# A change to a kernel

A Trainium2 kernel in raw Bass. Each change is traced through the code before it is run; then its result is given, and at the end why.

## The inputs

The reference program's inputs, by name, type and shape:

~~~text
x: float32 [6250, 256]
src: int32 [106250]
dst: int32 [106250]
edge_weight: float32 [106250]
L0_gnn_weight: float32 [256, 256]
L0_gnn_bias: float32 [256]
L1_gnn_W: float32 [256, 256]
L1_gnn_b: float32 [256]
L1_gnn_mag_w: float32 [1, 256]
L1_gnn_mag_b: float32 [1]
L1_gnn_attn_w: float32 [1, 512]
L2_gnn_W: float32 [256, 256]
L2_gnn_a: float32 [1, 512]
L3_gnn_w_neigh: float32 [256, 256]
L3_gnn_w_self: float32 [256, 256]
L3_gnn_b_self: float32 [256]
~~~

## The kernel

This version passes the check below. Parts that the changes do not touch are left out, as marked.

~~~python
from contextlib import ExitStack
import concourse.bass as bass
from concourse import mybir
P = 128
F32 = mybir.dt.float32
BF16 = mybir.dt.bfloat16
I32 = mybir.dt.int32
ALU = mybir.AluOpType
ACT = mybir.ActivationFunctionType
AX = mybir.AxisListType
N, D, E = 6250, 256, 106250
NB = -(-N // P)
TAIL = N - (NB - 1) * P
ET = -(-E // P)
EC = -(-ET // P)
W = D + 3
AUX, AUX2, AUX3 = D, D + 1, D + 2
RING = 16
HALF = RING // 2
S_REAL = ET + NB - 1
ITERS = -(-S_REAL // RING)
S = ITERS * RING
assert S - S_REAL <= 1
SH = S // 2
UN = 7
assert ITERS % 2 == 1
assert NB % UN == 0 and SH <= 512 and TAIL > 96
OUTER = NB // UN
ACC_BANKS = 4
SLOTS = 40
GR = 20
NG = S // GR
TURNS = S // SLOTS
BATCH = 5
HOTS = 10
CMP = 10
SUBS = GR // BATCH
OWN = 4
BIG = 2e30
LATE = 17
HALVES = ((0, 28), (28, NB))
BY_DVE = 5
# ... lines 43 to 49 stand in the diff
NG0 = S // GR0
SLOTS0 = 3 * GR0
B0 = GR0 // 2
HOTS0 = 8
X2_ACT = 3 * UN
LAND = 4
assert S % GR0 == 0 and SLOTS0 * W <= NB * D and 4 * OWN <= SLOTS
FAR = 1 << 20
MIN_NORM, LN_EPS = 1e-15, 1e-5
CLIP = 0.99999988079071044921875
MAX_BALL = 1.0 - 1e-5
LAYERS = 4
def gnn_program(nc, x, src, dst, edge_weight, w0, bias0, w1, b1, mag_w, mag_b, attn_w, w2, a2,
                w_neigh, w_self, b_self, out):
    with ExitStack() as ctx:
        def sb(name, shape, dt=F32):
            return ctx.enter_context(nc.sbuf_tensor(name, shape, dt))
        sems = {}
        def sem(name):
            if name not in sems:
                sems[name] = ctx.enter_context(nc.semaphore(name))
            return sems[name]
        X = sb("X", [P, NB, D])
        H = sb("H", [P, NB, W])
        A = sb("A", [P, NB, W])
        G = sb("G", [P, RING, W])
        onehot = sb("onehot", [P, RING, P])
        plain = sb("plain", [P, RING, P], BF16)
        src_tab = sb("src_tab", [P, S], I32)
        dst_tab = sb("dst_tab", [P, S])
        w_tab = sb("w_tab", [P, S])
        misc = sb("misc", [P, S])
        block_tab = misc[64:65, 0:S].bitcast(I32)
        same_tab = sb("same_tab", [P, S])
        bias_s = misc[32:33, 0:D]
        ones_row = misc[32:33, D:D + P]
        iota_b = sb("iota_b", [P, P], BF16)
        iota_node = sb("iota_node", [P, P])
        iota_part = sb("iota_part", [P, 1])
        ident = sb("ident", [P, P])
        wT = {n: sb(n, [P, 2, w]) for n, w in (("w0T", D + 1), ("w1T", W), ("w2T", D + 2), ("wnT", D), ("wsT", D))}
        zero_col = sb("zero_col", [P, 1])
        wide_rows = sb("wide_rows", [P, 4, D])
        wide = {n: wide_rows[:, j, :] for j, n in enumerate(("mag", "at_s", "at_t", "bb"))}
        wide["a_src"], wide["a_dst"] = wide["mag"], wide["at_s"]
        mag_b_col = sb("mag_b_col", [P, 1])
        bias_1 = wide_rows[:, 0:2, :].rearrange("p j d -> p (j d)")[:, 0:W]
        u_parts = wide["bb"].bitcast(BF16)
        vT = onehot[:, :, :].rearrange("p k e -> p (k e)")[:, 0:UN * D].rearrange("p (k d) -> p k d", k=UN)
        junk = G[:, 0:UN, 0:D]
        square_out = plain[:, 0:8, :].bitcast(F32).rearrange("p k e -> p (k e)").rearrange("p (k d) -> p k d", k=2)
# ... lines 101 to 122 left out
        def col(name):
            if name not in ncol:
                ncol[name] = len(ncol)
                assert len(ncol) <= 36
            return cols[:, ncol[name], :]
# ... lines 128 to 130 left out
        a_flat = A[:, :, :].rearrange("p b w -> p (b w)")
# ... lines 132 to 152 left out
        hots = onehot[:, 0:HOTS, :]
        spare = onehot[:, HOTS:, :].rearrange("p k e -> p (k e)")
# ... lines 155 to 223 left out
        FULL = (ET - 1) // P
        WHOLE = ET - 1 - FULL * P
        REST = E - (ET - 1) * P
# ... lines 227 to 235 left out
        def part_of(t, c):
            return t[:, c * UN:c * UN + UN]
        def sweep(eng, chain, step, then=None):
            with eng.Fori(0, OUTER) as i:
# ... lines 240 to 242 left out
            chain.n += OUTER
# ... lines 244 to 267 left out
        def _(sp):
            def rows_in(name, dram, t):
                sp.dma_start(t[:, 0:FULL, :], dram[0:FULL * P * P].rearrange("(c p e) -> p c e", c=FULL, p=P)).then_inc(sem("edges_in"), 16)
                sp.dma_start(t[0:WHOLE, FULL, :], dram[FULL * P * P:(ET - 1) * P].rearrange("(p e) -> p e", e=P)).then_inc(sem("edges_in"), 16)
                sp.dma_start(t[WHOLE:WHOLE + 1, FULL, 0:REST], dram[(ET - 1) * P:E].rearrange("(p e) -> p e", p=1)).then_inc(sem("edges_in"), 16)
# ... lines 273 to 276 left out
            last_of = dst[P - 1:P - 1 + (ET - 2) * P + 1:P]
            with nc.allow_non_contiguous_dma(reason="one number of each tile"):
                sp.dma_start(prev_i[1:P, 0:1], last_of[0:P - 1].rearrange("(p c) -> p c", c=1)).then_inc(sem("edges_in"), 16)
                for c in range(1, EC):
                    n = min(P, ET - c * P)
# ... lines 282 to 290 left out
            with nc.allow_non_contiguous_dma(reason="a column"):
                sp.dma_start(wT["w1T"][:, :, AUX:AUX + 1], mag_w.rearrange("o (c p) -> p c o", p=P)).then_inc(sem("vectors_in"), 16)
# ... lines 293 to 317 left out
            def x_back(q):
                sp.wait_ge(sem("x_kept"), 16 * OUTER * (q + 1))
                for c in (OUTER - 1, *range(OUTER - 1)):
                    if c + 1 < OUTER:
                        slots = min(SLOTS, -(-(c + 1) * UN * D // W))
                        sp.wait_ge(sem("used"), SLOTS + (q + 2) * S - SLOTS + (slots if c + 2 < OUTER else SLOTS))
# ... lines 324 to 337 left out
            for c in range(OUTER):
                keep_x(0, c)
            for c in range(OUTER):
# ... lines 341 to 352 left out
            for c in range(OUTER):
# ... lines 354 to 357 left out
            for c in range(OUTER - 2, OUTER):
# ... lines 359 to 361 left out
            for c in range(OUTER):
# ... lines 363 to 367 left out
            store_part(OUTER - 1)
            sp.wait_ge(sem("x_kept"), 16 * 3 * OUTER)
            for c in range(OUTER):
# ... lines 371 to 374 left out
            for c in range(OUTER - 1):
# ... lines 376 to 378 left out
            c = (OUTER - 1) * UN
# ... lines 380 to 382 left out
            sp.wait_ge(sem("out_stored"), 16 * (OUTER + 1))
        @block.gpsimd
        def _(pool):
# ... lines 386 to 398 left out
            def gathers(q):
                pool.wait_ge(sem("x_kept"), 16 * OUTER * (q + 1))
# ... lines 401 to 407 left out
            pool.memset(A[:, :, :], 0.0).then_inc(sem("sums_zero"), 1)
            pool.wait_ge(sem("table_stored"), 16 * OUTER)
            gathers_layer0()
            for q in range(3):
                pool.wait_ge(sem("table_stored"), 16 * OUTER * (q + 2))
                gathers(q)
        @block.tensor
        def _(pe):
# ... lines 416 to 442 left out
            def turn(n, source, b):
# ... lines 444 to 451 left out
                for c in range(2):
                    ins = pe.transpose(turned[j % 4][:, c * P:c * P + P], source[:, b, c * P:c * P + P], ident[:, :])
# ... lines 454 to 462 left out
            def transform(n, source, weight, width):
                for b in range(NB + 1):
                    if b < NB:
                        turn(n, source, b)
# ... lines 467 to 484 left out
            def sum_step(q, i, k):
# ... lines 486 to 491 left out
                pe.matmul(psum[:, k % ACC_BANKS, 0:W], hots[:, k % HOTS, :], ring[:, k, :],
# ... lines 493 to 582 left out
            def plain_sums():
                pe.wait_ge(sem("table_stored"), 16 * 4 * OUTER)
# ... lines 585 to 593 left out
            transform(0, A, wT["w0T"], D + 1)
# ... lines 595 to 599 left out
            transform(3, A, wT["wnT"], D)
        @block.scalar
        def _(act):
            chain = Chain(act, "act_step")
            def func(out_, in_, f, **kw):
                kw.setdefault("bias", zero_col[:, 0:1])
                return act.activation(out_, in_, f, **kw)
# ... lines 607 to 623 left out
                if f >= 2:
                    act.wait_ge(sem("own_row"), (f - 1) * B0)
                act.copy(oht[:, f % 2, :, :].rearrange("p k e -> p (k e)"),
                         hot_n[:, f % 2, :, :].rearrange("p k e -> p (k e)")).then_inc(sem("hot_f"), 1)
            def edge_roots(g):
                act.wait_ge(sem("sn2"), g + 1)
                func(en("sn"), en("sn2"), ACT.Sqrt).then_inc(sem("sn"), 1)
            def edge_logs(g):
                act.wait_ge(sem("sn_clipped"), g + 1)
                func(en("ln_p"), en("clip"), ACT.Ln, bias=tiny[:, 1:2])
                func(en("ln_m"), en("clip"), ACT.Ln, bias=tiny[:, 1:2], scale=-1.0).then_inc(sem("logs"), 1)
            def weighted_layer0():
                for g in range(-3, NG0):
                    for k in range(GR0):
                        if g >= 0:
                            if k == 0:
                                act.wait_ge(sem("coefs"), g + 1)
                            weigh0(g * GR0 + k)
                        if k == 4 and 0 <= g + 2 < NG0:
                            own_hots(2 * (g + 2) + 1)
                        if k == 8 and 0 <= g + 1 < NG0:
                            edge_roots(g + 1)
                        if k == 12 and 0 <= g + 1 < NG0:
                            edge_logs(g + 1)
                        if k == 15 and g + 3 < NG0:
                            own_hots(2 * (g + 3))
            def group_coefs(q, i, h):
                act.wait_ge(sem("z_ready"), i * 2 + (q * NG + h + 1))
                func(cg[h % 2], zg[h % 2], ACT.Exp).then_inc(sem("coef_ready"), 1)
                if q == 0:
                    func(fade, fall, ACT.Exp, bias=zero_col[0:1, 0:1]).then_inc(sem("fade"), 1)
                act.wait_ge(sem("coef_ready"), i * 2 + (q * NG + h + 3))
            def weigh(q, i, t):
                if t % CMP == 0:
                    act.wait_ge(sem("equal_in"), i * (SLOTS // CMP) + (q * (S // CMP) + t // CMP + 1))
                act.wait_ge(sem("used"), i * SLOTS + (SLOTS + (q + 1) * S + t + 1 - HOTS))
                func(hots[:, t % HOTS, :], equal[:, t % GR, :], ACT.Identity,
                     scale=cg[t // GR][:, t % GR:t % GR + 1]).then_inc(sem("hot_w"), 1)
            def dst_rows_in(i, first):
                act.wait_ge(sem("hot_t"), i * (2 * SUBS) + (first + 1))
                act.sem_inc(sem("act_go"), 1)
                m = first % 2
# ... lines 666 to 671 stand in the diff
                    func(H[:, b, 0:D], A[:, b, 0:D], ACT.Relu, scale=col("t1")[:, b:b + 1]).then_inc(sem("elu_in"), 1)
                if b:
                    act.wait_ge(sem("elu_in"), b)
                    func(H[:, b - 1, 0:D], H[:, b - 1, 0:D], ACT.Exp, scale=-1.0).then_inc(sem("elu_exp"), 1)
            def weighted(q):
                if q == 1:
                    act.wait_ge(sem("table_stored"), 16 * 3 * OUTER)
                    for first in range(SUBS):
                        dst_rows_in(0, first)
                group_coefs(q, 0, 0)
                def turn(i, last):
                    for h in range(2):
                        for k in range(GR):
# ... lines 685 to 690 stand in the diff
                            group_coefs(q, i, h + 1)
                for i in range(TURNS):
                    turn(i, i == TURNS - 1)
            def rstd(n):
                act.wait_ge(sem("var_ready"), n + 1)
                func(col("std"), mv[:, :, 1], ACT.Sqrt, bias=tiny[:, 0:1]).then_inc(sem("std_ready"), 1)
            def norm_first(b):
                func(H[:, b, 0:D], X[:, b, :], ACT.Relu, bias=col("nmr")[:, b:b + 1],
                     scale=col("rstd")[:, b:b + 1]).then_inc(sem("normed_first"), 1)
            def square_first(b):
                act.wait_ge(sem("normed_first"), b + 1)
                if b >= UN:
                    act.wait_ge(sem("x2_act"), b - UN + 1)
                func(vT[:, b % UN, :], H[:, b, 0:D], ACT.Square, accum_out=H[:, b, AUX2:AUX2 + 1]).then_inc(sem("x2_act"), 1)
            def root_part(n, c):
                act.wait_ge(sem("var_part"), (n - 1) * OUTER + c + 1)
                func(part_of(col("std"), c), mv[:, c * UN:c * UN + UN, 1], ACT.Sqrt, bias=tiny[:, 0:1]).then_inc(sem("std_part"), 1)
            def norm_block(n, b):
                if b % UN == 0:
# ... lines 710 to 719 stand in the diff
                for b in range(NB + 3):
                    if b < NB:
                        norm_block(n, b)
                    if 0 < b <= NB:
                        keep_turned(n, b - 1)
                    if squares and b > 2:
                        act.wait_ge(sem("product_kept"), n * NB + b + 2)
                        square_block(H[:, b - 3, 0:D], "mm", b - 3, 3 * NB + b - 3)
                    if b < NB and b % UN == 3 and b // UN + 1 < OUTER:
                        root_part(n, b // UN + 1)
            rstd(0)
            act.wait_ge(sem("rstd_ready"), 1)
            act.wait_ge(sem("tables_summed"), 1)
            for b in range(FREE):
                norm_first(b)
            for b in range(UN):
                square_first(b)
            act.wait_ge(sem("rows_kept"), 1)
            for b in range(FREE, NB):
                norm_first(b)
            for b in range(UN, X2_ACT):
                square_first(b)
            def asked(n):
                act.wait_ge(sem("arg_ready"), n)
            asked(1)
            func(tiny[:, 3:4], tiny[:, 2:3], ACT.Sqrt).then_inc(sem("value_ready"), 1)
            asked(2)
            func(tiny[:, 4:5], tiny[:, 3:4], ACT.Tanh).then_inc(sem("value_ready"), 1)
            weighted_layer0()
            def roots(n, h, *pairs):
                asked(n)
                for out_, in_ in pairs:
                    ins = func(half(out_, h), half(in_, h), ACT.Sqrt)
                ins.then_inc(sem("value_ready"), 1)
            def logs(n, h):
                asked(n)
                func(half("ln_p", h), half("f1", h), ACT.Ln, bias=tiny[:, 1:2])
                func(half("ln_m", h), half("f1", h), ACT.Ln, bias=tiny[:, 1:2], scale=-1.0).then_inc(sem("value_ready"), 1)
            def tanhs(n, h, out_, in_):
                asked(n)
                func(half(out_, h), half(in_, h), ACT.Tanh).then_inc(sem("value_ready"), 1)
            for b in range(NB):
                act.wait_ge(sem("mixed"), b + 1)
                square_block(A[:, b, 0:D], "aa", b, b)
# ... lines 764 to 768 left out
            for b in range(NB + 1):
                if b < NB:
                    act.wait_ge(sem("mixed"), NB + b + 1)
                    square_block(A[:, b, 0:D], "vv", b, NB + b)
                if b:
                    keep_turned(0, b - 1)
                if b == 4:
                    tanhs(6, 1, "f0", "f0")
                if b == 31:
                    roots(7, 0, ("f0", "f0"), ("f2", "f2"))
                if b == 35:
                    logs(8, 0)
                if b == 40:
                    tanhs(9, 0, "f3", "f3")
            roots(10, 1, ("f0", "f0"), ("f2", "f2"))
            for b in range(NB + 1):
                if b < NB:
                    act.wait_ge(sem("mixed"), 2 * NB + b + 1)
                    func(H[:, b, 0:D], A[:, b, 0:D], ACT.Relu).then_inc(sem("cut"), 1)
                if b:
                    act.wait_ge(sem("cut"), b)
                    square_block(H[:, b - 1, 0:D], "rr", b - 1, 2 * NB + b - 1)
                if b == 3:
                    logs(11, 1)
                if b == 8:
                    tanhs(12, 1, "f3", "f3")
                if b == 29:
                    roots(13, 0, ("f0", "f0"), ("f3", "rr"))
                if b == 33:
                    logs(14, 0)
                if b == 38:
                    tanhs(15, 0, "f1", "f0")
            roots(16, 1, ("f0", "f0"), ("f3", "rr"))
            logs(17, 1)
            root_part(1, 0)
            tanhs(18, 1, "f1", "f0")
            norm_and_turn(1, squares=True)
            asked(19)
            func(col("f0"), col("f0"), ACT.Sqrt)
            func(col("mag"), H[:, :, AUX], ACT.Sigmoid, bias=mag_b_col[:, 0:1]).then_inc(sem("value_ready"), 1)
            act.wait_ge(sem("scale_ready"), 1)
            for c in range(BY_DVE, OUTER):
                for b in part(c):
# ... lines 812 to 820 stand in the diff
            norm_and_turn(2)
            weighted(1)
            for b in range(S - ET - ELU_LAG, NB + 1):
                elu_parts(b)
            for cs in ((0,), (1, 2), (3, 4), (5, 6)):
                for c in cs:
                    root_part(3, c)
                for c in cs:
                    for b in part(c):
                        norm_block(3, b)
            for b in range(NB):
                act.wait_ge(sem("late_turned"), b + 1)
                act.wait_ge(sem("late_product"), b)
                act.copy(late_v, late_turned).then_inc(sem("late_kept"), 1)
            for b in range(NB):
                keep_turned(3, b)
        @block.vector
        def _(dve):
            chain = Chain(dve, "vec_step")
            ts, tt, stt = dve.tensor_scalar, dve.tensor_tensor, dve.scalar_tensor_tensor
            dve.memset(rows_i["dst"], FAR).then_inc(sem("edges_padded"), 1)
            dve.memset(rows_i["src"], 0).then_inc(sem("edges_padded"), 1)
            dve.memset(rows_f["w"], 0.0).then_inc(sem("edges_padded"), 1)
            chain(dve.memset(prev_i, FAR))
            dve.memset(prev_i[0:1, 0:1], -P).then_inc(sem("edges_padded"), 3)
            chain(dve.memset(X[:, NB - 1, :], 0.0))
            dve.sem_inc(sem("x_padded"), 1)
            chain(dve.memset(zero_col[:, :], 0.0))
            dve.memset(tiny[:, 1:2], 1.0)
            dve.memset(ones_row, 1.0)
            chain(dve.memset(tiny[:, 0:1], LN_EPS))
            dve.sem_inc(sem("small_consts"), 1)
            dve.sem_inc(sem("product_kept"), 4)
            dve.sem_inc(sem("sum_added"), ACC_BANKS)
            dve.sem_inc(sem("hot_w"), GR)
            dve.sem_inc(sem("hot_t"), 2)
            dve.sem_inc(sem("own_taken"), 2)
            dve.wait_ge(sem("iotas"), 3)
            dve.wait_ge(sem("edges_in"), 16 * (9 + EC))
            dve.tensor_copy(ident_b[:, :], ident[:, :])
            dve.tensor_copy(iota_s, iota_i)
            dve.tensor_copy(tno, tno_i)
# ... lines 863 to 877 left out
            for c in range(EC):
                ins = stt(pick[:, c, :], iota_s, t_end[:, c:c + 1], pick[:, c, :], ALU.is_le, ALU.mult)
# ... lines 880 to 889 left out
            tt(col("t0"), m0, m1, ALU.add)
            tt(col("t1"), v0, v1, ALU.add)
            chain(tt(col("t2"), m0, m1, ALU.subtract))
            ts(mv[:, :, 0], col("t0"), 0.5, None, ALU.mult)
            chain(stt(col("t2"), col("t2"), 0.25, col("t2"), ALU.mult, ALU.mult))
            stt(mv[:, :, 1], col("t1"), 1.0 / D, col("t2"), ALU.mult, ALU.add).then_inc(sem("var_ready"), 1)
            dve.wait_ge(sem("std_ready"), 1)
            chain(dve.reciprocal(col("rstd"), col("std")))
            stt(col("nmr"), mv[:, :, 0], -1.0, col("rstd"), ALU.mult, ALU.mult).then_inc(sem("rstd_ready"), 1)
            dve.wait_ge(sem("tables_summed"), 1)
            for h in range(2):
# ... lines 901 to 906 left out
                chain(stt(dst_tab[:, a:z], iota_s[:, a:z], -float(P), psum[:, h, 0:SH], ALU.mult, ALU.add))
# ... lines 908 to 949 left out
            def add_sum(q, i, t, at, same=None):
# ... lines 951 to 954 left out
                total = blk(A, at, 0, W)
                stt(total, total, same, psum[:, t % ACC_BANKS, 0:W], ALU.mult, ALU.add).then_inc(sem("sum_added"), 1)
# ... lines 957 to 974 left out
            def rows(source, k_scale, b):
                return ts(blk(source, b), blk(source, b), colb(k_scale, b), None, ALU.mult)
            dve.memset(H[:, :, AUX], -0.5)
            chain(dve.memset(H[:, :, AUX3], 0.0))
            dve.sem_inc(sem("aux_kept"), 1)
            for b in range(X2_ACT, NB):
# ... lines 981 to 983 left out
                stt(junk[:, b % UN, :], H[:, b, 0:D], 1.0, H[:, b, 0:D], ALU.mult, ALU.mult,
                    accum_out=H[:, b, AUX2:AUX2 + 1]).then_inc(sem("x2_dve"), 1)
# ... lines 986 to 989 left out
            for j, name in ((AUX2, "at_s"), (AUX3, "at_t")):
                for c in range(2):
                    chain(stt(junk[:, c, :], wT["w1T"][:, c, 0:D], 1.0, wide[name], ALU.mult, ALU.mult,
                              accum_out=wT["w1T"][:, c, j:j + 1]))
                chain(stt(junk[:, 2, :], bias_1[:, 0:D], 1.0, wide[name], ALU.mult, ALU.mult,
                          accum_out=col("rho")[:, j - AUX2:j - AUX2 + 1]))
            dve.memset(bias_1[:, AUX:AUX + 1], 0.0)
            chain(dve.tensor_copy(bias_1[:, AUX2:W], col("rho")[:, 0:2]))
            chain(stt(junk[:, 0, :], wide["bb"], 1.0, wide["bb"], ALU.mult, ALU.mult, accum_out=tiny[:, 2:3]))
            scalar_func(ts(tiny[:, 2:3], tiny[:, 2:3], MIN_NORM ** 2, None, ALU.max))
            scalar_func(dve.reciprocal(tiny[:, 5:6], tiny[:, 3:4]))
            chain(tt(tiny[:, 5:6], tiny[:, 5:6], tiny[:, 4:5], ALU.mult))
            chain(ts(wide["bb"], wide["bb"], tiny[:, 5:6], None, ALU.mult))
            chain(stt(junk[:, 0, :], wide["bb"], 1.0, wide["bb"], ALU.mult, ALU.mult, accum_out=tiny[:, 6:7]))
            for c in range(2):
                chain(stt(junk[:, 1 + c, :], wT["w0T"][:, c, 0:D], 1.0, wide["bb"], ALU.mult, ALU.mult,
                          accum_out=wT["w0T"][:, c, D:D + 1]))
            chain(ts(col("om"), col("x2"), -1.0, 1.0, ALU.mult, ALU.add))
            chain(ts(col("t0"), col("om"), MIN_NORM, None, ALU.max))
            chain(dve.reciprocal(col("t1"), col("t0")))
            chain(ts(col("t1"), col("t1"), 2.0, MIN_NORM, ALU.mult, ALU.max))
            ts(col("hl"), col("t1"), 0.5, None, ALU.mult)
            chain(dve.reciprocal(col("r"), col("t1")))
            chain(ts(col("r"), col("r"), 2.0, None, ALU.mult))
            dve.sem_inc(sem("rows0_free"), 1)
            dve.wait_ge(sem("table_stored"), 16 * OUTER)
            dve.tensor_copy(H[:, :, AUX], col("x2")).then_inc(sem("own_squares"), 1)
# ... lines 1017 to 1022 left out
            def own_dot(s):
# ... lines 1024 to 1030 left out
                stt(junk0[:, q, k % 2, at:at + D + 1], psum[:, 4 + s % 4, 0:D + 1], 1.0, ring0[:, s % SLOTS0, 0:D + 1],
                    ALU.mult, ALU.mult, accum_out=en(f"dot{q}")[:, k:k + 1]).then_inc(sem("own_used"), 1)
# ... lines 1033 to 1038 left out
            def edge_distances(g):
# ... lines 1040 to 1045 left out
                chain(stt(en("d2"), en(f"dot{q}"), -2.0, y2, ALU.mult, ALU.add))
# ... lines 1047 to 1050 left out
                chain(dve.reciprocal(en("inv"), en("inv")))
                stt(en("d2"), en("d2"), 0.0, en("inv"), ALU.max, ALU.mult)
                chain(stt(en("den"), en("den"), 0.0, en("inv"), ALU.max, ALU.mult))
                chain(tt(en("den"), en("d2"), en("den"), ALU.mult))
                ts(en("sn2"), en("den"), MIN_NORM ** 2, None, ALU.max).then_inc(sem("sn2"), 1)
            def edge_scales(g):
                dve.wait_ge(sem("sn"), g + 1)
                ts(en("clip"), en("sn"), CLIP, None, ALU.min).then_inc(sem("sn_clipped"), 1)
                chain(dve.reciprocal(en("r"), en("sn")))
                chain(stt(en("r"), en("r"), 0.5, en("inv"), ALU.mult, ALU.mult))
# ... lines 1061 to 1089 left out
            chain(ts(col("t0"), A[:, :, AUX3], -1.0, None, ALU.mult))
            def scale(b, name):
                rows(A, name, b).then_inc(sem("scaled"), 1)
            def mix(q, b, other, name):
                dve.wait_ge(sem("scaled"), q * NB + b + 1)
                stt(A[:, b, 0:D], other, col(name)[:, b:b + 1], A[:, b, 0:D], ALU.mult, ALU.add).then_inc(sem("mixed"), 1)
            def dot(b, left, right, name):
                stt(junk[:, b % UN, :], left, 1.0, right, ALU.mult, ALU.mult,
                    accum_out=col(name)[:, b:b + 1]).then_inc(sem("dotted"), 1)
# ... lines 1099 to 1101 left out
            def mobius(h, x2, y2, xy):
                num1, t1, inv = half("num1", h), half("t1", h), half("inv", h)
                chain(stt(num1, half(xy, h), 2.0, y2, ALU.mult, ALU.add))
                tt(t1, half(x2, h), y2, ALU.mult)
                chain(ts(num1, num1, 1.0, None, ALU.add))
                chain(stt(t1, half(xy, h), 2.0, t1, ALU.mult, ALU.add))
                chain(ts(t1, t1, 1.0, MIN_NORM, ALU.add, ALU.max))
                chain(dve.reciprocal(inv, t1))
            def half_log(h):
                chain(tt(half("t3", h), half("ln_p", h), half("ln_m", h), ALU.subtract))
                chain(ts(half("t3", h), half("t3", h), 0.5, None, ALU.mult))
                chain(dve.reciprocal(half("t4", h), half("f0", h)))
            def move_1(h):
                dve.wait_ge(sem("squared"), HALVES[h][1])
                dve.wait_ge(sem("dotted"), HALVES[h][1])
                ask(ts(half("f0", h), half("aa", h), MIN_NORM ** 2, None, ALU.max))
            def move_2(h):
# ... lines 1119 to 1121 left out
                chain(dve.reciprocal(half("t2", h), half("t1", h)))
                ask(tt(half("f0", h), half("t1", h), half("hl", h), ALU.mult))
            def move_3(h):
# ... lines 1125 to 1129 left out
                chain(tt(half("y2", h), half("t1", h), half("aa", h), ALU.mult))
# ... lines 1131 to 1134 left out
            def turn_1(h):
                dve.wait_ge(sem("squared"), NB + HALVES[h][1])
# ... lines 1137 to 1147 left out
            def turn_4(h):
                answered()
                rho, hl = half("rho", h), half("hl", h)
                chain(dve.reciprocal(half("t4", h), half("f2", h)))
# ... lines 1152 to 1154 left out
                chain(tt(half("xy", h), rho, A[:, HALVES[h][0]:HALVES[h][1], AUX], ALU.mult))
# ... lines 1156 to 1161 left out
            def log_1(h):
                dve.wait_ge(sem("squared"), 2 * NB + HALVES[h][1])
                dve.wait_ge(sem("dotted"), 2 * NB + HALVES[h][1])
                ask(ts(half("f0", h), half("aa", h), MIN_NORM ** 2, None, ALU.max))
# ... lines 1166 to 1171 left out
            def log_4(h):
                answered()
                t1, t2 = half("t1", h), half("t2", h)
                chain(dve.reciprocal(t1, half("f0", h)))
# ... lines 1176 to 1178 left out
                chain(dve.reciprocal(t2, t2))
# ... lines 1180 to 1182 left out
            for j in range(NB + 2):
                if j < NB:
                    scale(j, "om")
                if 0 <= j - 1 < NB:
                    mix(0, j - 1, H[:, j - 1, 0:D], "t0")
                if j >= 2:
                    dve.wait_ge(sem("mixed"), j - 1)
                    dot(j - 2, H[:, j - 2, 0:D], A[:, j - 2, 0:D], "xa")
# ... lines 1191 to 1196 left out
            for j in range(NB + 7):
# ... lines 1198 to 1201 left out
                if 0 <= j - 6 < NB:
                    keep_product(0, j - 6, A[:, j - 6, 0:D + 1])
                if 0 <= j - 7 < NB:
                    dve.wait_ge(sem("product_kept"), 4 + j - 6)
                    dot(j - 7, A[:, j - 7, 0:D], A[:, j - 7, 0:D], "mm")
# ... lines 1207 to 1220 left out
            for j in range(NB + 2):
# ... lines 1222 to 1225 left out
                if j >= 2:
                    dve.wait_ge(sem("mixed"), 2 * NB + j - 1)
                    dot(j - 2, A[:, j - 2, 0:D], A[:, j - 2, 0:D], "aa")
# ... lines 1229 to 1247 left out
            def var_part(n, c):
                dve.wait_ge(sem("stats"), (n - 1) * NB + c * UN + UN)
                now = part_of(stats, c)
                m0, m1, v0, v1 = now[:, :, 1], now[:, :, 4], now[:, :, 2], now[:, :, 5]
                two, odd, off = part_of(col("msum"), c), part_of(col("vsum"), c), part_of(col("moff"), c)
# ... lines 1253 to 1255 left out
                chain(stt(off, off, 0.25, off, ALU.mult, ALU.mult))
                stt(mv[:, c * UN:c * UN + UN, 1], odd, 1.0 / D, off, ALU.mult, ALU.add).then_inc(sem("var_part"), 1)
            def finish_part(n, c):
                dve.wait_ge(sem("std_part"), (n - 1) * OUTER + c + 1)
                chain(dve.reciprocal(part_of(col("rstd"), c), part_of(col("std"), c)))
                stt(part_of(col("nmr"), c), part_of(col("msum"), c), -0.5, part_of(col("rstd"), c), ALU.mult,
                    ALU.mult).then_inc(sem("rstd_part"), 1)
            def norm_pipe(n, update, evac, part_done):
                for c in range(-2, OUTER):
                    for k in range(UN):
                        if c >= 0:
                            evac(c * UN + k)
                        if c + 2 < OUTER:
# ... lines 1269 to 1271 left out
                        if k == 3 and 0 <= c + 1 < OUTER:
                            finish_part(n, c + 1)
                    if c + 2 < OUTER:
                        block_stats(n, (c + 2) * UN + UN - 1)
                        var_part(n, c + 2)
                    if c >= 0 and part_done is not None:
                        part_done(c)
            def add_to_x(b):
                return stt(X[:, b, :], A[:, b, 0:D], col("t1")[:, b:b + 1], X[:, b, :], ALU.mult,
                           ALU.add).then_inc(sem("x_new"), 1)
            def best_scores(i, h):
                ring_in(0, i, h)
                at = ring[:, h % 2 * GR:h % 2 * GR + GR, :]
                chain(tt(tg, at[:, :, AUX3], not_own[:, bass.ds(i * SLOTS + h * GR, GR)], ALU.add))
                tt(cand, tg, at[:, :, AUX2], ALU.max).then_inc(sem("scores"), 1)
            def row_maxima(i, h):
                chain(dve.tensor_copy(cut, blk(cuts, i * 2 + h, 0, P + 1)))
                dve.wait_ge(sem("scores_t"), i * 2 + (h + 1))
                dve.tensor_tensor_scan(run_max, cut[:, 0:P], psum[0:GR, 4, 0:P], -BIG, ALU.add, ALU.max)
                dve.tensor_tensor_scan(back_max[:, ::-1], cut[:, 1:P + 1][:, ::-1], psum[0:GR, 4, 0:P][:, ::-1], -BIG,
                                       ALU.add, ALU.max).then_inc(sem("ends"), 1)
            def row_links(i, h):
                s0 = i * SLOTS + h * GR
                dve.wait_ge(sem("ends_t"), i * 2 + (h + 1))
                chain(dve.tensor_copy(run_row[:, 0:1], run_row[:, GR:GR + 1]))
                dve.tensor_tensor_scan(back_row[:, 0:GR][:, ::-1], no_back[:, bass.ds(s0, GR)],
                                       psum[0:1, 5, GR:2 * GR][:, ::-1], -BIG, ALU.add, ALU.max)
                chain(dve.tensor_tensor_scan(run_row[:, 1:GR + 1], no_pass[:, bass.ds(s0, GR)], psum[0:1, 5, 0:GR],
                                             run_row[:, 0:1], ALU.add, ALU.max))
                tt(link_in, run_row[:, 0:GR], no_link[:, bass.ds(s0, GR)], ALU.add)
                tt(link_out, back_row[:, 1:GR + 1], no_link[:, bass.ds(s0 + 1, GR)], ALU.add).then_inc(sem("links"), 1)
                dve.wait_ge(sem("links"), i * 2 + (h + 1))
                chain(tt(peak, link_in[:, 0:1], back_row[:, 0:1], ALU.max))
                ts(fall, run_row[:, 0:1], peak, 0.0, ALU.subtract, ALU.min)
            def group_maxima(i, h):
                dve.wait_ge(sem("links_t"), i * 2 + (h + 1))
                chain(dve.tensor_copy(links, psum[0:GR, 6, 0:2]))
                chain(dve.tensor_tensor_scan(back_max, cut[:, 0:P], psum[0:GR, 4, 0:P], links[:, 0:1], ALU.add, ALU.max))
                dve.tensor_tensor_scan(run_max[:, ::-1], cut[:, 1:P + 1][:, ::-1], back_max[:, ::-1], links[:, 1:2],
                                       ALU.add, ALU.max).then_inc(sem("maxima"), 1)
            def softmax_exponents(i, h):
                dve.wait_ge(sem("maxima_t"), i * 2 + (h + 1))
                dve.wait_ge(sem("coef_ready"), i * 2 + (h + 1))
                tt(zg[h % 2], ring[:, h % 2 * GR:h % 2 * GR + GR, AUX2], psum[:, 7, 0:GR],
                   ALU.subtract).then_inc(sem("z_ready"), 1)
            def fade_first(i, h):
# ... lines 1318 to 1323 stand in the diff
                equals(0, 0, 0)
                equals(0, 0, CMP)
                best_scores(0, 0)
                row_maxima(0, 0)
                row_links(0, 0)
                group_maxima(0, 0)
                softmax_exponents(0, 0)
                def turn(i, last):
                    for h in range(2):
                        at = blocks_at(mybir.EngineType.DVE, i * SLOTS + h * GR, GR)
# ... lines 1334 to 1339 stand in the diff
                                equals(0, i, (h + 1) * GR)
                            if k == 6:
                                best_scores(i, h + 1)
                            if k == 8:
                                row_maxima(i, h + 1)
                            if k == 10:
                                row_links(i, h + 1)
                            if k == 12:
                                group_maxima(i, h + 1)
                            if k == 14:
                                softmax_exponents(i, h + 1)
                            if k == 17:
                                equals(0, i, (h + 1) * GR + CMP)
                for i in range(TURNS):
                    turn(i, i == TURNS - 1)
            def split_u():
                dve.memset(u_parts, 0.0)
                parts = u_parts.rearrange("p (b c) -> p c b", c=OWN)[:, :, 0:NB]
                chain(dve.tensor_copy(col("t0"), col("u")))
                for c in range(3):
                    chain(dve.tensor_copy(parts[:, c, :], col("t0")))
                    if c < 2:
                        chain(tt(col("t0"), col("t0"), parts[:, c, :], ALU.subtract))
                dve.sem_inc(sem("u_parts"), 1)
            def turned_hots(i, first):
                dve.wait_ge(sem(f"dst_rows{first % 2}"), i * (16 * SUBS) + 16 * (first // 2 + 1))
                dve.wait_ge(sem("own_done"), i * (2 * SUBS) + (first + 1))
                ts(hot_t[:, first % 2, :, :].rearrange("p k e -> p (k e)"),
                   dst_rows[:, first % 2, :, :].rearrange("p k e -> p (k e)"), iota_part[:, 0:1], None,
                   ALU.is_equal).then_inc(sem("hot_t"), 1)
            def leaky_exponents(i, h):
                ring_in(1, i, h)
                dve.wait_ge(sem("own_done"), i * (2 * SUBS) + (2 + SUBS * (h + 1)))
                dve.tensor_reduce(tg, psum[:, 4 + h % 2, 0:GR * OWN].rearrange("p (k c) -> p k c", c=OWN)[:, :, 0:3], AX.X,
                                  ALU.add).then_inc(sem("own_taken"), 1)
                dve.wait_ge(sem("own_taken"), i * 2 + (h + 3))
                chain(tt(tg, tg, ring[:, h % 2 * GR:h % 2 * GR + GR, AUX2], ALU.add))
                chain(ts(cand, tg, -0.2, None, ALU.mult))
                dve.wait_ge(sem("coef_ready"), i * 2 + (NG + h + 1))
                stt(zg[h % 2], tg, -1.0, cand, ALU.mult, ALU.min).then_inc(sem("z_ready"), 1)
            def weight_2(b):
                dve.reciprocal(col("t1")[:, b:b + 1], A[:, b, AUX:AUX + 1]).then_inc(sem("weights_2"), 1)
            def weighed(b):
                dve.wait_ge(sem("elu_in"), b + 1)
                ts(A[:, b, 0:D], A[:, b, 0:D], col("t1")[:, b:b + 1], 0.0, ALU.mult, ALU.min).then_inc(sem("weighed"), 1)
            def elu(b):
                dve.wait_ge(sem("elu_exp"), b + 1)
                dve.wait_ge(sem("weighed"), b + 1)
                stt(A[:, b, 0:D], H[:, b, 0:D], -1.0, A[:, b, 0:D], ALU.add, ALU.subtract).then_inc(sem("elu"), 1)
            def scored_sums():
# ... lines 1390 to 1396 left out
                def turn(i, last):
                    for h in range(2):
                        at = blocks_at(mybir.EngineType.DVE, i * SLOTS + h * GR, GR)
                        for k in range(GR):
                            add_sum(1, i, h * GR + k, at[k])
                            done = i * SLOTS + h * GR + k - ET
                            if 0 <= done < NB - 1:
                                weight_2(done)
                            if done >= 10:
                                weighed(done - 10)
                            if done >= 11:
                                elu(done - 11)
# ... lines 1409 to 1435 left out
                        b, late = divmod(i * SLOTS + t, LATE)
                        if b < NB and late == 14:
                            dve.wait_ge(sem("late_product"), b + 1)
                            dve.wait_ge(sem(f"x_again{b // UN % 2}"), 16 * (b // UN // 2 + 1))
                            tt(H[:, b, 0:D], late_product, x_again[b // UN % 2][:, b % UN, :], ALU.add).then_inc(sem("self_in"), 1)
                for i in range(TURNS):
                    turn(i, i == TURNS - 1)
            dve.wait_ge(sem("x_in"), 64)
            def add_hidden(b):
                stt(X[:, b, :], H[:, b, 0:D], col("t1")[:, b:b + 1], X[:, b, :], ALU.mult,
                    ALU.add).then_inc(sem("x_new"), 1)
                if b == 2:
                    log_1(1)
                if b == 5:
                    clip_2(1)
                if b == 9:
                    log_3(1)
                if b == 13:
                    log_4(1)
            def keep_biased(b):
                dve.wait_ge(sem("product"), NB + b + 1)
                tt(H[:, b, :], product[(NB + b) % 4], bias_1, ALU.add).then_inc(sem("product_kept"), 1)
            norm_pipe(1, add_hidden, keep_biased, None)
            dve.wait_ge(sem("product_kept"), 4 + 2 * NB)
            dve.wait_ge(sem("squared"), 4 * NB)
            scalar_func(ts(col("f0"), col("mm"), 1e-24, None, ALU.max))
            chain(dve.reciprocal(col("t1"), col("f0")))
            chain(stt(col("t1"), col("mag"), 1.5, col("t1"), ALU.mult, ALU.mult))
            dve.sem_inc(sem("scale_ready"), 1)
            dve.memset(H[:, :, AUX], 1.0)
            tt(H[:, :, AUX2], H[:, :, AUX2], col("t1"), ALU.mult)
            chain(tt(H[:, :, AUX3], H[:, :, AUX3], col("t1"), ALU.mult))
            chain(ts(H[:, :, AUX3], H[:, :, AUX3], -1.0, -1e9, ALU.mult, ALU.add))
            for c in range(OUTER):
                if c < BY_DVE:
                    for b in part(c):
                        ins = rows(H, "t1", b)
                    ins.then_inc(sem("rows_scaled"), 1)
            dve.memset(ones0, 1.0).then_inc(sem("ones0"), 1)
            dve.memset(run_row[:, GR:GR + 1], 0.0)
            chain(dve.memset(back_row[:, GR:GR + 1], -BIG))
            dve.wait_ge(sem("first_dst"), 1)
# ... lines 1478 to 1499 stand in the diff
            chain(tt(col("t2"), col("t1"), col("f0"), ALU.mult))
            ts(col("t3"), col("t2"), 0.95, None, ALU.is_gt)
            chain(ts(col("t4"), col("t2"), 1e-8, None, ALU.add))
            chain(dve.reciprocal(col("t4"), col("t4")))
            chain(ts(col("t4"), col("t4"), 0.95, -1.0, ALU.mult, ALU.add))
            chain(tt(col("t4"), col("t4"), col("t3"), ALU.mult))
            chain(ts(col("t4"), col("t4"), 1.0, None, ALU.add))
            chain(tt(col("t1"), col("t1"), col("t4"), ALU.mult))
            def x_in_again(q, b):
                late = b // UN in X_LATE
                dve.wait_ge(sem(f"x_back{late:d}"), 16 * (q + 1) * (len(X_LATE) if late else OUTER - len(X_LATE)))
            def add_to_x2(b):
                x_in_again(0, b)
                add_to_x(b)
            def scores_in(c):
                dve.wait_ge(sem("product_kept"), 4 + 2 * NB + c * UN + UN)
                chain(dve.tensor_copy(part_of(col("u"), c), H[:, c * UN:c * UN + UN, AUX]))
                dve.memset(H[:, c * UN:c * UN + UN, AUX], -1.0).then_inc(sem("scores_in"), 1)
            norm_pipe(2, add_to_x2, lambda b: keep_product(2, b, H[:, b, 0:D + 2]), scores_in)
            split_u()
            scored_sums()
            chain(tt(A[:, NB - 1, AUX:AUX + 1], A[:, NB - 1, AUX:AUX + 1], tiny[:, 7:8], ALU.subtract))
            weight_2(NB - 1)
            dve.wait_ge(sem("table_stored"), 16 * 3 * OUTER)
            dve.memset(H[:, :, AUX:W], 1.0)
            for b in range(S - ET - 10, NB):
                weighed(b)
                elu(b - 1)
            elu(NB - 1)
            def add_elu(b):
                x_in_again(1, b)
                dve.wait_ge(sem("elu"), b + 1)
                tt(X[:, b, :], X[:, b, :], A[:, b, 0:D], ALU.add).then_inc(sem("x_new"), 1)
            for b in range(NB + 1):
                if b < NB:
                    add_elu(b)
                if b >= 1:
                    c, k = divmod(b - 1, UN)
                    block_stats(3, b - 1)
                    if k == UN - 1:
                        var_part(3, c)
                    for f in FINISH.get((c, k), ()):
# ... lines 1542 to 1545 left out
            chain(ts(col("t0"), A[:, :, AUX], 1.0, None, ALU.max))
            chain(dve.reciprocal(col("t0"), col("t0")))
            for j in range(NB + 4):
                if j < NB:
                    rows(A, "t0", j).then_inc(sem("means"), 1)
# ... lines 1551 to 1569 left out
~~~

## The check

Each version is built for the chip and then run in the instruction-level simulator with its race detector on. The run must end, and the outputs must be finite and agree with the reference within bounds. A version can fail by a data race, a semaphore race, a deadlock, NaN or inf, wrong values, a read of memory that it has not written, or a refusal by the build. The simulator fills memory that was never written with NaN and refuses most reads of bytes that still belong to an earlier tile.

## Change 1, to the kernel above

~~~diff
--- before.py
+++ after.py
@@ -43,7 +43,7 @@
 FINISH = {(1, 3): (0,), (3, 3): (1, 2), (5, 3): (3, 4), (6, 6): (5, 6)}
 X_LATE = (3, 4, 5)
 ELU_LAG = HOTS + 2
-SQ_ACT = 37
+SUM_LAG = HOTS + 2
 CW = S + 4
 assert S % SLOTS == 0 and SLOTS == 2 * GR
 GR0 = 16
@@ -666,6 +666,9 @@
                 act.dma_start(dst_rows[:, m, :, :],
                               rows_dram[bass.ds(i * SLOTS + first * BATCH, BATCH), :].rearrange("(o k) e -> o k e", o=1)
                               .to_broadcast([P, BATCH, P])).then_inc(sem(f"dst_rows{m}"), 16)
+            def square_sum(b):
+                act.wait_ge(sem("combined"), b + 1)
+                square_block(A[:, b, 0:D], "aa", b, 4 * NB + b, wide_rows[:, 2:4, :])
             def elu_parts(b):
                 if b < NB:
                     act.wait_ge(sem("weights_2"), b + 1)
@@ -685,6 +688,8 @@
                             if q == 1 and k in (0, 3, 7, 11) and not (last and h):
                                 dst_rows_in(i, SUBS + h * SUBS + (0, 3, 7, 11).index(k))
                             weigh(q, i, h * GR + k)
+                            if q == 0 and i * SLOTS + h * GR + k >= ET + UN + SUM_LAG:
+                                square_sum(i * SLOTS + h * GR + k - ET - UN - SUM_LAG)
                             if q == 1 and i * SLOTS + h * GR + k >= ET + ELU_LAG:
                                 elu_parts(i * SLOTS + h * GR + k - ET - ELU_LAG)
                         if not (last and h):
@@ -710,10 +715,10 @@
                     act.wait_ge(sem("rstd_part"), (n - 1) * OUTER + b // UN + 1)
                 func(H[:, b, 0:D], X[:, b, :], ACT.Relu, bias=col("nmr")[:, b:b + 1],
                      scale=col("rstd")[:, b:b + 1]).then_inc(sem("normed"), 1)
-            def square_block(source, name, b, m):
+            def square_block(source, name, b, m, into=square_out):
                 if m >= 2:
                     act.wait_ge(sem("squared"), m - 1)
-                func(square_out[:, m % 2, :], source, ACT.Square, accum_out=col(name)[:, b:b + 1]).then_inc(sem("squared"), 1)
+                func(into[:, m % 2, :], source, ACT.Square, accum_out=col(name)[:, b:b + 1]).then_inc(sem("squared"), 1)
             def norm_and_turn(n, squares=False):
                 if n > 1:
                     root_part(n, 0)
@@ -812,9 +817,8 @@
                     ins = func(H[:, b, 0:D], H[:, b, 0:D], ACT.Identity, scale=col("t1")[:, b:b + 1])
                 ins.then_inc(sem("rows_scaled_act"), 1)
             weighted(0)
-            for b in range(SQ_ACT):
-                act.wait_ge(sem("combined"), b + 1)
-                square_block(A[:, b, 0:D], "aa", b, 4 * NB + b)
+            for b in range(S - ET - UN - SUM_LAG, NB):
+                square_sum(b)
             asked(20)
             chain(func(col("f0"), col("f0"), ACT.Sqrt))
             func(col("f1"), col("f0"), ACT.Tanh).then_inc(sem("value_ready"), 1)
@@ -1318,6 +1322,12 @@
                 dve.wait_ge(sem("fade_t"), i * 2 + (h + 1))
                 chain(stt(fade_1, psum[:, 7, P:P + 1], -1.0, is_first[:, bass.ds(i * 2 + h, 1)], ALU.add, ALU.mult))
                 chain(ts(same_g[:, h:h + 1], fade_1, 1.0, same_tab[:, bass.ds(i * SLOTS + h * GR, 1)], ALU.add, ALU.mult))
+            def totals(c):
+                total = A[:, c * UN:c * UN + UN, AUX]
+                chain(ts(part_of(col("t0"), c), total, 1e-10, None, ALU.add))
+                chain(dve.reciprocal(part_of(col("t0"), c), part_of(col("t0"), c)))
+            def combine(b):
+                stt(A[:, b, 0:D], A[:, b, 0:D], col("t0")[:, b:b + 1], H[:, b, 0:D], ALU.mult, ALU.add).then_inc(sem("combined"), 1)
             def softmax_sums():
                 chain(dve.tensor_copy(iota_psum, iota_node[:, :]))
                 dve.wait_ge(sem("links_in"), 16 * 5)
@@ -1334,6 +1344,11 @@
                         fade_first(i, h)
                         for k in range(GR):
                             add_sum(0, i, h * GR + k, at[k], same_g[:, h:h + 1] if k == 0 else None)
+                            done = i * SLOTS + h * GR + k - ET - UN
+                            if done >= 0 and done % UN == 0 and done // UN + 1 < OUTER:
+                                totals(done // UN)
+                            if done >= 0:
+                                combine(done)
                             if last and h:
                                 continue
                             if k == 3:
@@ -1478,22 +1493,15 @@
             chain(ts(is_first, psum[:, 7, 2 * P:2 * P + NG], iota_part[:, 0:1], None, ALU.is_equal))
             softmax_sums()
             dve.wait_ge(sem("sum_added"), ACC_BANKS + 2 * S)
-            chain(ts(col("t0"), A[:, :, AUX], 1e-10, None, ALU.add))
-            chain(dve.reciprocal(col("t0"), col("t0")))
-            for b in range(NB):
-                stt(A[:, b, 0:D], A[:, b, 0:D], col("t0")[:, b:b + 1], H[:, b, 0:D], ALU.mult, ALU.add).then_inc(sem("combined"), 1)
-            dve.wait_ge(sem("combined"), NB)
-            for b in range(SQ_ACT, NB):
-                ins = stt(junk[:, b % UN, :], A[:, b, 0:D], 1.0, A[:, b, 0:D], ALU.mult, ALU.mult,
-                          accum_out=col("aa")[:, b:b + 1])
-                if b + UN >= NB:
-                    chain(ins)
+            totals(OUTER - 1)
+            for b in range(S - ET - UN, NB):
+                combine(b)
             dve.wait_ge(sem("vectors_in"), 16 * 5)
             for c in range(2):
                 for j, name in enumerate(("a_src", "a_dst")):
                     chain(stt(junk[:, 2 * c + j, :], wT["w2T"][:, c, 0:D], 1.0, wide[name], ALU.mult, ALU.mult,
                               accum_out=wT["w2T"][:, c, D + j:D + j + 1]))
-            dve.wait_ge(sem("squared"), 4 * NB + SQ_ACT)
+            dve.wait_ge(sem("squared"), 5 * NB)
             scalar_func(ts(col("f0"), col("aa"), MIN_NORM ** 2, None, ALU.max))
             chain(dve.reciprocal(col("t1"), col("f0")))
             chain(tt(col("t1"), col("t1"), col("f1"), ALU.mult))
~~~

### Trace

**Step 1. Hunks in order.**
- Constants: `SQ_ACT = 37` goes and `SUM_LAG = HOTS + 2` = 12 comes.
- ScalarE `square_sum(b)`: waits `combined` >= b+1, reads A block b, writes `wide_rows[:, 2:4, :]` and `col("aa")`, increments `squared`.
- ScalarE `turn`: calls `square_sum` after `weigh` in layer q == 0.
- `square_block`: new parameter `into`, default `square_out`.
- After `weighted(0)`: the loop of 37 becomes the remainder of the squares.
- VectorE: new `totals(c)` (A's AUX column, `col("t0")`) and `combine(b)` (A, `t0`, H, `combined`).
- VectorE `softmax_sums` turn: calls them after `add_sum`.
- VectorE tail: the full-width totals, the 49 combines, the wait on `combined` >= NB and the 12 VectorE squares go. `totals(OUTER - 1)`, the remaining combines and a wait `squared` >= 5*NB take their place.

**Step 2. Numbers.** N=6250 gives NB=49. E=106250 gives ET=831. S_REAL=879, S=880, TURNS=22, OUTER=7, and the last slot t is 879. `i` is a Python integer, so the new conditions fold at build time.

**Step 3. Coverage of the blocks.** On VectorE, done = t - 838. The first is t=838, done 0: `totals(0)`, `combine(0)`. A middle one is t=859, done 21: `totals(3)`, `combine(21)`. The last is t=879, done 41: `combine(41)`. `totals` runs at done 0, 7, 14, 21, 28 and 35, so c=0..5, and the guard `done // UN + 1 < OUTER` gives 6 < 7 at the last one. After the loop come `totals(6)` and `combine` over range(42, 49). Block 42 is the first of part 6, so no combine uses a part not yet computed. On ScalarE, t=850 gives b=0 and t=879 gives b=29; the tail range(30, 49) gives the rest. Each block is combined once and squared once.

**Step 4. Is a block final when it is combined?** Each slot advances either the tile or the block, so slot t has tile + block = t with tile <= 830, and the block is at least t-830. `totals(c)` at t=838+7c reads blocks up to 7c+6. Slot t works on block >= 7c+8, and slot t-1 on >= 7c+7. The last write to block 7c+6 is therefore slot t-2 or earlier. Slot 879 is padding: does it touch an old block? It likely lands in block 48, the last one; block 48 is combined only after the loop. In the other layer `weight_2(done)` reads block t-831, a tighter margin than the new one.

**Step 5. Read after write on VectorE.** The Trainium skill's VectorE page says the pipeline drain does not make a same-engine read after write safe, so a semaphore is needed. `totals` reads AUX written by slot t-2 at the latest, and `add_sum` increments `sum_added`. Its waits (951 to 954) are left out. The running sum reads its own previous result, so an effective wait on the previous slot is required there, and `weight_2` leans on the same wait for a write one slot nearer. `totals` chains both of its instructions, so `combine` has `t0` ready. Both in-flight neighbours, `add_sum(t)` and `add_sum(t+1)`, touch blocks >= b+8 while `combine(b)` touches block b, so they do not overlap.

**Step 6. H as operand of `combine`.** Rows of H for parts 5 and 6 come from ScalarE (`rows_scaled_act`). Does VectorE know they are complete at t=838? The gathers begin after `table_stored`, and the sums VectorE waits for use gathered rows, so the path ScalarE, store, gather, TensorE, VectorE is closed before slot 0. No printed line writes H columns 0:D in this loop. The next writer is `norm_block(2, b)`, which follows `root_part(2, 0)` and its wait on `var_part`, incremented by VectorE after the combines. The readers that store the table only read H.

**Step 7. Can ScalarE's new wait close a cycle?** At t=850+b ScalarE has already issued `weigh(t)` and waits for VectorE slot 838+b. That slot needs TensorE slot 838+b, whose hot tile ScalarE issued 12 slots earlier. Group boundary: VectorE in group 43 (t=860..879) starts with `fade_first`, needing `group_coefs` for group 43. ScalarE issues that after slot 859, whose own wait is `combined` >= 10, slot 847; VectorE reaches this in group 42. Equals: at VectorE slot 857 (k=17) the second half of `equal` may require ScalarE to have passed slot 859. ScalarE before that weigh has waited at most for `combined` >= 9, slot 846, which is already issued. At slot 843 (k=3) it may require `weigh(849)`, before any square. `softmax_exponents(i, h+1)` at slot 854 waits for coefficients of an earlier group. Every wait points backwards.

**Step 8. `squared` counts.** Before this layer the count is 4*49=196; VectorE's `squared` >= 4*NB wait precedes it. `square_sum(0)` has m=196, waits 195; b=1 has m=197, waits 196; b=48 has m=244, waits 243. The final count is 245 = 5*NB, which VectorE waits for. Two alternating halves with a wait for m-2 cover the rewrite. `combined` ends at 49 with only VectorE adding, so nobody else meets the waits.

**Step 9. The new output buffer.** `wide_rows[:, 2:4, :]` has shape [128, 2, 256]; index m%2 picks rows 2 (`at_t`) and 3 (`bb`). Both are read by VectorE before `combined` can rise, so ScalarE's writes come after. `a_src` and `a_dst` live in rows 0 and 1 and are what the `w2T` products read; `bias_1` reaches element 259 of rows 0 and 1 only. `u_parts` is row 3: `split_u` zeroes it after VectorE's `squared` >= 245 wait. Could a softmax scratch alias rows 2 and 3? Lines 101 to 152 are left out, so that cannot be read; no printed alias does so. The same goes for `col("t0")` and `col("aa")`: no printed line in the loop uses them.

**Step 10. Removed waits.** The wait `combined` >= NB protected VectorE's own squares, which are gone. Later VectorE readers of A (`add_to_x`) follow `squared` >= 245, which implies ScalarE saw `combined` = 49. The `w2T` products write `junk` 0 to 3 after `sum_added` and chained instructions, with each product chained. ScalarE's request 20 comes after its squares, and VectorE asks only after 245, so the order agrees.

**Step 11. Operands and names.** `combine` has two SBUF inputs that start at partition 0, so the hang rule for different quadrants is not met. `square_block` is defined before `weighted(0)` is called. The `part_of` slices and the AUX slice are both [128, 7]. No printed use of `SQ_ACT` remains. ScalarE reading A while `add_sum` writes another block by register is already the pattern of `elu_parts`, whose blocks are likewise final.

**Step 12. Weighing.** No fault was found. The riskiest access is the square output in `wide_rows[:, 2:4, :]` during the loop, closed on the printed side by `dve.wait_ge(sem("squared"), 5 * NB)` before `split_u`, with the unseen aliases as the remainder of the risk. Second is `totals` reading sums early, closed by the slot bound t-830. The forecast is that the version passes.

Verdict before the run: it passes the check (chance of passing: 84 in 100).

### Result

The version passed the check. It also gave the right result on a Trainium2 chip.

## Why change 1 passed

A near version failed with a data race:

~~~text
RaceCondition: Single-core race (core 0)
WRITE(A) without proper synchronization with prior op READ(A) which is Activation instruction #2672, but this WRITE is only synchronized with Activation instructions through #2664.
Prior Instruction I-50277 : ACT Activation wait:S[squared]>=231 out=[dt.float32@wide_rows_set+512:[[1024, 128], [1, 256]], dt.float32@cols_set+183:[[1764, 128], [1, 1]]] in=[dt.float32@A_set+9324:[[12691, 128], [1, 256]], dt.float32@zero_col_set:[[1, 128], [1, 1]], 1, 0] func=ActivationFunctionType.Square  update:S[squared]++1
[cut]
~~~

From that version to this one:

~~~diff
--- before.py
+++ after.py
@@ -1495,5 +1495,5 @@
             dve.wait_ge(sem("sum_added"), ACC_BANKS + 2 * S)
             totals(OUTER - 1)
-            for b in range(NB - 2 * UN + 1, NB):
+            for b in range(S - ET - UN, NB):
                 combine(b)
             dve.wait_ge(sem("vectors_in"), 16 * 5)
~~~

The easiest place to break is the seam between the loop and its remainder. In the loop `done` is t - 838, so `combine(done)` covers blocks 0 to 41. `for b in range(S - ET - UN, NB)` starts at 880 - 831 - 7 = 42 and adds the last seven. Each block is rewritten once, before its one increment of `combined`, and `square_sum(b)` waits for `combined` >= b + 1.

The near version's `NB - 2 * UN + 1` is 36, so blocks 36 to 41 were combined twice. The message names the read in ScalarE's square of block 36: A offset 9324 is 36 * 259, and `squared` >= 231 is the wait for m = 232 = 196 + 36. The first `combine(36)`, at slot 874, already released that square. The message does not print the writer; it is likely the second `combine(36)`, which has no wait for that square. The rule, from the message, is that a write must be synchronized with the prior read of the same bytes.

By the code, the second pass would also multiply by `t0` and add H again, and the 43rd increment would come from block 36, so the wait for block 42 could be met early (not run).

The sums are final in time if block >= t - 830 at slot t. The code that builds the block table is left out; the pass agrees with that bound.

The trace in hindsight. The forecast was right. Step 3 decided it, by counting the loop's blocks 0 to 41 and the remainder 42 to 48 and concluding that "Each block is combined once and squared once". Steps 4 and 8 complete it with the slot bound and the `squared` count.



Step 5 rested on left-out waits in `add_sum`, step 9 on left-out aliases, step 4 on the unseen block table and a guess about the padding slot, and steps 6 and 7 on gathers, table stores and TensorE waits that are not printed. The simulator's pass settles these for the checker; the separate correct run on a Trainium2 chip shows a right result there, though not that every ordering is guaranteed.

To carry over. When in-place block work moves partly into a pipelined loop, check that the remainder starts at exactly the block after the loop's last. An overlap rewrites a block whose reader the first pass has already released.
